# A change to a kernel

A Trainium2 kernel in Tile for eight cores. Each change is traced through the code before it is run; then its result is given, and at the end why.

## The inputs

From the reference program:

~~~python
kernel_name = 'mk_seq_preln_d1_jaxref_r8_c805de'
~~~

The reference program's inputs, by name, type and shape, before any split over the cores:

~~~text
L0_attn_x: bfloat16 [8, 512, 128]
L0_attn_ln0_g: bfloat16 [128]
L0_attn_ln0_b: bfloat16 [128]
L0_attn_ln1_g: bfloat16 [128]
L0_attn_ln1_b: bfloat16 [128]
L0_attn_time_decay: bfloat16 [128]
L0_attn_time_first: bfloat16 [128]
L0_attn_tm_k: bfloat16 [128]
L0_attn_tm_v: bfloat16 [128]
L0_attn_tm_r: bfloat16 [128]
L0_attn_Wk: bfloat16 [128, 128]
L0_attn_Wv: bfloat16 [128, 128]
L0_attn_Wr: bfloat16 [128, 128]
L0_attn_Wo: bfloat16 [128, 128]
L0_attn_cm_k: bfloat16 [128]
L0_attn_cm_r: bfloat16 [128]
L0_attn_Wck: bfloat16 [128, 512]
L0_attn_Wcv: bfloat16 [512, 128]
L0_attn_Wcr: bfloat16 [128, 128]
L0_ffn_ln1_g: bfloat16 [128]
L0_ffn_ln1_b: bfloat16 [128]
L0_ffn_ln2_g: bfloat16 [128]
L0_ffn_ln2_b: bfloat16 [128]
L0_ffn_Wq: bfloat16 [128, 128]
L0_ffn_Wk: bfloat16 [128, 128]
L0_ffn_Wv: bfloat16 [128, 128]
L0_ffn_Wo: bfloat16 [128, 128]
L0_ffn_Wg: bfloat16 [128, 8]
L0_ffn_W1: bfloat16 [8, 128, 512]
L0_ffn_b1: bfloat16 [8, 512]
L0_ffn_W2: bfloat16 [8, 512, 128]
L0_ffn_b2: bfloat16 [8, 128]
~~~

## The kernel

This version passes the check below. Lines that stand in the diff are not repeated here, as marked.

~~~python
import concourse.bass as bass
import concourse.tile as tile
from concourse import mybir
from concourse.masks import make_identity
from concourse.libnrt import PhysicalAddress, get_dma_mask_from_physical, logical_to_physical_core_id
F32 = mybir.dt.float32
BF = mybir.dt.bfloat16
HF = mybir.dt.float16
ACT = mybir.ActivationFunctionType
ALU = mybir.AluOpType
T, C, FF, E, H = 512, 128, 512, 8, 16
EPS = 1e-5
SHIFT = 40.0
def input_shard_spec():
    return {"L0_attn_x": (("core_a", "core_b", "hbm"), None, None)}
def kernel(tc, ins, outs):
    nc = tc.nc
    V, S, G, P = nc.vector, nc.scalar, nc.gpsimd, nc.tensor
    A = lambda n: ins["L0_attn_" + n]
    Fn = lambda n: ins["L0_ffn_" + n]
    out = outs[0]
    with tc.sbuf_pool(name="w", bufs=1) as wp, tc.sbuf_pool(name="a", bufs=1) as ap:
        def wt(shape, dt=BF, name=None):
            return wp.tile(shape, dt, name=name)
        def at(shape, dt=BF, name=None):
            return ap.tile(shape, dt, name=name)
        S.preload_act_table_set("natural_log_exp_and_others")
        xtok = at([128, 4, 128], BF, "xtok")
        names = [("a", "ln0_g"), ("a", "ln0_b"), ("a", "tm_k"), ("a", "tm_v"), ("a", "tm_r"),
                 ("a", "time_decay"), ("a", "time_first")]
        names2 = [("a", "ln1_g"), ("a", "ln1_b"), ("a", "cm_k"), ("a", "cm_r"),
                  ("f", "ln1_g"), ("f", "ln1_b"), ("f", "ln2_g"), ("f", "ln2_b")]
        NV, NV2 = len(names), len(names2)
# ... lines 34 to 40 stand in the diff
        make_identity(nc, ident[:])
        def load(name, src, shape, eng):
            t = wt(shape, BF, name)
            eng.dma_start(out=t[:], in_=src)
            return t
        wk = load("wk", A("Wk")[:], [128, 128], nc.scalar)
        wv = load("wv", A("Wv")[:], [128, 128], nc.sync)
        wr = load("wr", A("Wr")[:], [128, 128], nc.sync)
        wo = load("wo", A("Wo")[:], [128, 128], G)
        for i in range(NV2):
            (nc.sync if i % 2 else G).dma_start(out=vrow2[i:i + 1, :], in_=src[names2[i]][:].unsqueeze(0))
        wck = load("wck", A("Wck")[:], [128, 512], nc.sync)
        wcr = load("wcr", A("Wcr")[:], [128, 128], G)
        wcv = load("wcv", A("Wcv")[:].rearrange("(c p) d -> p c d", p=128), [128, 4, 128], nc.sync)
        fq = load("fq", Fn("Wq")[:], [128, 128], nc.sync)
        fk = load("fk", Fn("Wk")[:], [128, 128], nc.sync)
        fv = load("fv", Fn("Wv")[:], [128, 128], nc.sync)
        fo = load("fo", Fn("Wo")[:], [128, 128], nc.sync)
        fg = load("fg", Fn("Wg")[:], [128, 8], nc.sync)
        b2 = load("b2", Fn("b2")[:], [8, 128], nc.sync)
        b1r = load("b1r", Fn("b1")[:].rearrange("e (c p) -> (e c) p", p=128), [32, 128], nc.sync)
# ... lines 62 to 76 stand in the diff
        vec2 = wt([128, 8], F32, "vec2")
        hm = wt([128, 4], F32, "hm")
        b1t = wt([128, 32], F32, "b1t")
        ctxT = at([128, 512], HF, "ctxT")
# ... lines 81 to 109 stand in the diff
                V.bn_stats(out=st0[:, n, :], in_=xtok[:, n, :])
            for n in range(4):
                V.bn_aggr(out=mv0[:, n, :], in_=st0[:, n, :])
            lr0 = at([128, 2, 4], F32, "lr0")
            r0 = at([128, 2, 4], F32, "r0")
# ... lines 115 to 405 stand in the diff
                    if rank:
                        pa = PhysicalAddress.from_phys(phys[0], node_id=arm.node_id_4)
                        cc.remote_dma(every[:, rank, fs], yo[:, fs], remote_sem=cc.sems[f], pid=pa.pnc,
                                      routing_id=pa.rid,
                                      dma_engine_mask=get_dma_mask_from_physical(phys[rank], phys[0]))
                    else:
                        if f == 0:
# ... lines 413 to 418 stand in the diff
~~~

## The check

Each version is built for the chip and then run in the instruction-level simulator with its race detector on. The run must end, and the outputs must be finite and agree with the reference within bounds. A version can fail by a data race, a semaphore race, a deadlock, NaN or inf, wrong values, a read of memory that it has not written, or a refusal by the build. The simulator fills memory that was never written with NaN and refuses most reads of bytes that still belong to an earlier tile. Tile gives a tile its slot at its first write; tiles of one tag take their slots in the order in which the code first writes them, while other ready work may be reordered; a deadlock over slots is found when the kernel is built.

## Change 1, to the kernel above

~~~diff
--- before.py
+++ after.py
@@ -34,7 +34,7 @@
         vrow = wt([NV, 128], BF, "vrow")
         vrow2 = wt([NV2, 128], BF, "vrow2")
         src = {sn: (A(sn[1]) if sn[0] == "a" else Fn(sn[1])) for sn in names + names2}
-        nc.sync.dma_start(out=xtok[:], in_=A("x")[0].rearrange("(p n) c -> p n c", p=128))
+        nc.sync.dma_start(out=xtok[:].rearrange("p (f k) c -> p f k c", f=2), in_=A("x")[0].rearrange("(f p k) c -> p f k c", f=2, k=2))
         for i in range(NV):
             (nc.sync if i % 2 else nc.scalar).dma_start(out=vrow[i:i + 1, :], in_=src[names[i]][:].unsqueeze(0))
         ident = wt([128, 128], BF, "ident")
@@ -62,15 +62,15 @@
         w1 = load("w1", Fn("W1")[:].rearrange("e d f -> d e f"), [128, 8, 512], nc.sync)
         w2 = load("w2", Fn("W2")[:].rearrange("e (c p) d -> p e c d", p=128), [128, 8, 4, 128], nc.sync)
         identh = wt([128, 128], HF, "identh")
-        V.tensor_copy(out=identh[:], in_=ident[:])
         cm = wt([128, 128], BF, "cm")
         jm = wt([128, 128], BF, "jm")
         G.memset(jm[:], 1.0 / 128)
-        V.tensor_tensor(out=cm[:], in0=ident[:], in1=jm[:], op=ALU.subtract)
         eps1 = wt([128, 1], F32, "eps1")
         G.memset(eps1[:], EPS)
         eps2 = wt([128, 1], F32, "eps2")
         G.memset(eps2[:], EPS * EPS)
+        c30 = wt([128, 1], F32, "c30")
+        G.memset(c30[:], 30.0)
         every = at([128, 8, 512], BF, "every")
         G.memset(every[:], 0.0)
         vec = wt([128, 8], F32, "vec")
@@ -81,29 +81,12 @@
         xmT = at([128, 512], HF, "xmT")
         xl2 = at([128, 512], HF, "xl2")
         qT = at([128, 512], HF, "qT")
+        kf = at([128, 512], HF, "kf")
         km = at([128, 4, 512], HF, "km")
         vaug = at([128, 4, 16, 9], HF, "vaug")
         with tc.psum_pool(name="pm", bufs=8) as pm:
             def ps(shape=(128, 512), dt=F32):
                 return pm.tile(list(shape), dt, name="ps")
-            V.tensor_reduce(out=hm[:], in_=ident[:].rearrange("p (g j d) -> p j g d", g=4, j=4),
-                            axis=mybir.AxisListType.XY, op=ALU.add)
-            def stats(xc, tag):
-                sq = at([128, 512], BF, "sq" + tag)
-                S.activation(out=sq[:], in_=xc[:], func=ACT.Square)
-                var = ps()
-                P.matmul(var[:], lhsT=jm[:], rhs=sq[:], start=True, stop=True)
-                return var
-            def rstd(var, tag, scale, epst):
-                lv = at([128, 512], F32, "lv" + tag)
-                S.activation(out=lv[:], in_=var[:], func=ACT.Ln, bias=epst[:], scale=scale)
-                r = at([128, 512], F32, "rs" + tag)
-                S.activation(out=r[:], in_=lv[:], func=ACT.Exp, scale=-0.5)
-                return r
-            def affine(dst, xc, r, g, b, tag):
-                xh = at([128, 512], HF, "xh" + tag)
-                V.tensor_tensor(out=xh[:], in0=xc[:], in1=r[:], op=ALU.mult)
-                V.tensor_scalar(out=dst, in0=xh[:], scalar1=g, scalar2=b, op0=ALU.mult, op1=ALU.add)
             st0 = at([128, 4, 6], F32, "st0")
             mv0 = at([128, 4, 2], F32, "mv0")
             for n in range(4):
@@ -115,291 +98,363 @@
             S.activation(out=lr0[:, 0, :], in_=mv0[:, :, 1], func=ACT.Ln, bias=eps2[:], scale=1.0 + EPS)
             S.activation(out=lr0[:, 1, :], in_=mv0[:, :, 1], func=ACT.Ln, bias=eps1[:], scale=1.0)
             S.activation(out=r0[:], in_=lr0[:], func=ACT.Exp, scale=-0.5)
-            xbt = at([128, 4, 128], HF, "xbt")
-            xlt = at([128, 4, 128], HF, "xlt")
-            px = ps((128, 4, 128), HF)
-            for n in range(4):
-                V.tensor_scalar(out=xbt[:, n, :], in0=xtok[:, n, :], scalar1=mv0[:, n, 0:1],
-                                scalar2=r0[:, 0, n:n + 1], op0=ALU.subtract, op1=ALU.mult)
-                P.transpose(px[:, n, :], xbt[:, n, :], identh[:])
+            V.tensor_copy(out=identh[:], in_=ident[:])
             pv = ps((128, 8), BF)
             P.transpose(pv[:, :NV], vrow[:], ident[:NV, :NV])
             V.tensor_copy(out=vec[:, :NV], in_=pv[:, :NV])
             col = {sn: vec[:, i:i + 1] for i, sn in enumerate(names)}
             col.update({sn: vec2[:, i:i + 1] for i, sn in enumerate(names2)})
+            xbt = at([128, 4, 128], HF, "xbt")
+            xlt = at([128, 4, 128], HF, "xlt")
             xa = at([128, 514], HF, "xa")
             G.memset(xa[:, 0:2], 0.0)
-            V.tensor_scalar(out=xa[:, 2:514].rearrange("c (p n) -> c n p", n=4), in0=px[:],
-                            scalar1=col[("a", "ln0_g")], scalar2=col[("a", "ln0_b")], op0=ALU.mult, op1=ALU.add)
+            for f in range(2):
+                px = ps((128, 2, 128), HF)
+                for k in range(2):
+                    n = 2 * f + k
+                    V.tensor_scalar(out=xbt[:, n, :], in0=xtok[:, n, :], scalar1=mv0[:, n, 0:1],
+                                    scalar2=r0[:, 0, n:n + 1], op0=ALU.subtract, op1=ALU.mult)
+                    P.transpose(px[:, k, :], xbt[:, n, :], identh[:])
+                V.tensor_scalar(out=xa[:, 2 + 256 * f:258 + 256 * f].rearrange("c (p k) -> c k p", k=2), in0=px[:],
+                                scalar1=col[("a", "ln0_g")], scalar2=col[("a", "ln0_b")], op0=ALU.mult, op1=ALU.add)
+            def mixw(w, t, n, tag, eng):
+                wa = wt([128, n], HF, "wa" + tag)
+                wb = wt([128, n], HF, "wb" + tag)
+                eng.tensor_scalar(out=wa[:], in0=w[:], scalar1=t, scalar2=None, op0=ALU.mult)
+                eng.tensor_tensor(out=wb[:], in0=w[:], in1=wa[:], op=ALU.subtract)
+                return wa, wb
+            dw = wt([128, 1], F32, "dw")
+            S.activation(out=dw[:], in_=col[("a", "time_decay")], func=ACT.Exp)
+            V.tensor_scalar(out=dw[:], in0=dw[:], scalar1=-1.0, scalar2=None, op0=ALU.mult)
+            wka, wkb = mixw(wk, col[("a", "tm_k")], 128, "k", V)
+            wva, wvb = mixw(wv, col[("a", "tm_v")], 128, "v", G)
+            wra, wrb = mixw(wr, col[("a", "tm_r")], 128, "r", G)
+            def hv(t, f, o=0):
+                return t[:, o + 256 * f:o + 256 * f + 256]
+            def mix2(wa, wb, x, f, pt):
+                P.matmul(pt, lhsT=wa, rhs=hv(x, f, 2), start=True, stop=False)
+                P.matmul(pt, lhsT=wb, rhs=hv(x, f, 1), start=False, stop=True)
+            pp = at([128, 512], F32, "pp")
+            ar = at([128, 4, 512], HF, "ar")
+            gg = at([128, 512], F32, "gg")
+            G.memset(ar[:, 0, 0:1], 0.0)
+            G.memset(gg[:, 0:1], 0.0)
+            ku = at([128, 512], F32, "ku")
+            e1 = at([128, 512], F32, "e1")
+            e2 = at([128, 512], HF, "e2")
+            ff = at([128, 2, 512], HF, "ff")
+            vb = at([128, 512], HF, "vb")
+            sr = at([128, 512], F32, "sr")
+            srh = at([128, 512], HF, "srh")
+            ab = at([128, 2, 514], HF, "ab")
+            G.memset(ab[:, :, 0:2], 0.0)
+            ev = at([128, 512], HF, "ev")
+            fv2 = at([128, 512], HF, "fv2")
+            den = at([128, 512], HF, "den")
+            ld = at([128, 512], F32, "ld")
+            rd = at([128, 512], HF, "rd")
+            num = at([128, 512], HF, "num")
+            rwkv = at([128, 512], HF, "rwkv")
+            kp, vp, rp = [None] * 2, [None] * 2, [None] * 2
+            HH = range(2)
+            for f in HH:
+                kp[f] = ps((128, 256))
+                mix2(wka[:], wkb[:], xa, f, kp[f][:])
+                V.tensor_tensor_scan(out=hv(pp, f), data0=dw[:].broadcast_to([128, 256]), data1=kp[f][:],
+                                     initial=-1e38 if f == 0 else pp[:, 255:256], op0=ALU.add, op1=ALU.max)
+                lo = 1 if f == 0 else 256
+                hi = 256 * f + 256
+                S.activation(out=hv(ku, f), in_=kp[f][:], func=ACT.Identity, bias=col[("a", "time_first")])
+                V.scalar_tensor_tensor(out=ar[:, 0, lo:hi], in0=pp[:, lo - 1:hi - 1], scalar=dw[:], in1=pp[:, lo:hi],
+                                       op0=ALU.add, op1=ALU.subtract)
+                S.activation(out=hv(e1, f), in_=hv(ar[:, 0, :], f), func=ACT.Exp)
+                V.tensor_tensor(out=hv(ar[:, 1, :], f), in0=kp[f][:], in1=hv(pp, f), op=ALU.subtract)
+                S.activation(out=hv(e2, f), in_=hv(ar[:, 1, :], f), func=ACT.Exp)
+                G.tensor_tensor(out=gg[:, lo:hi], in0=ku[:, lo:hi], in1=pp[:, lo - 1:hi - 1], op=ALU.subtract)
+                vp[f] = ps((128, 256))
+                mix2(wva[:], wvb[:], xa, f, vp[f][:])
+                S.activation(out=hv(vb, f), in_=vp[f][:], func=ACT.Copy)
+                V.tensor_tensor_scan(out=hv(ab[:, 1, :], f, 2), data0=hv(e1, f), data1=hv(e2, f),
+                                     initial=0.0 if f == 0 else ab[:, 1, 257:258], op0=ALU.mult, op1=ALU.add)
+                V.tensor_tensor(out=hv(ev, f), in0=hv(e2, f), in1=hv(vb, f), op=ALU.mult)
+                V.tensor_tensor_scan(out=hv(ab[:, 0, :], f, 2), data0=hv(e1, f), data1=hv(ev, f),
+                                     initial=0.0 if f == 0 else ab[:, 0, 257:258], op0=ALU.mult, op1=ALU.add)
+                V.tensor_scalar(out=hv(ar[:, 2, :], f), in0=hv(gg, f), scalar1=-1.0, scalar2=0.0, op0=ALU.mult, op1=ALU.min)
+                V.tensor_scalar(out=hv(ar[:, 3, :], f), in0=hv(gg, f), scalar1=0.0, scalar2=None, op0=ALU.min)
+                fsl = slice(256 * f, hi)
+                S.activation(out=ff[:, :, fsl], in_=ar[:, 2:4, fsl], func=ACT.Exp)
+                G.tensor_tensor(out=hv(fv2, f), in0=ff[:, 1, fsl], in1=hv(vb, f), op=ALU.mult)
+                V.tensor_tensor(out=hv(den, f), in0=ff[:, 0, fsl], in1=hv(ab[:, 1, :], f, 1), op=ALU.mult)
+                V.tensor_tensor(out=hv(den, f), in0=hv(den, f), in1=ff[:, 1, fsl], op=ALU.add)
+                S.activation(out=hv(ld, f), in_=hv(den, f), func=ACT.Ln)
+                S.activation(out=hv(rd, f), in_=hv(ld, f), func=ACT.Exp, scale=-1.0)
+                rp[f] = ps((128, 256))
+                mix2(wra[:], wrb[:], xa, f, rp[f][:])
+                S.activation(out=hv(sr, f), in_=rp[f][:], func=ACT.Relu, bias=c30[:])
+                S.activation(out=hv(sr, f), in_=hv(sr, f), func=ACT.Exp, scale=-1.0, bias=c30[:])
+                S.activation(out=hv(sr, f), in_=hv(sr, f), func=ACT.Ln, bias=1.0)
+                S.activation(out=hv(srh, f), in_=hv(sr, f), func=ACT.Exp, scale=-1.0)
+                V.tensor_tensor(out=hv(num, f), in0=ff[:, 0, fsl], in1=hv(ab[:, 0, :], f, 1), op=ALU.mult)
+                V.tensor_tensor(out=hv(num, f), in0=hv(num, f), in1=hv(fv2, f), op=ALU.add)
+                V.tensor_tensor(out=hv(num, f), in0=hv(num, f), in1=hv(srh, f), op=ALU.mult)
+                V.tensor_tensor(out=hv(rwkv, f), in0=hv(num, f), in1=hv(rd, f), op=ALU.mult)
             for n in range(4):
                 G.tensor_scalar(out=xlt[:, n, :], in0=xtok[:, n, :], scalar1=mv0[:, n, 0:1],
                                 scalar2=r0[:, 1, n:n + 1], op0=ALU.subtract, op1=ALU.mult)
-            def mixw(w, t, n, tag):
-                wa = wt([128, n], HF, "wa" + tag)
-                wb = wt([128, n], HF, "wb" + tag)
-                G.tensor_scalar(out=wa[:], in0=w[:], scalar1=t, scalar2=None, op0=ALU.mult)
-                G.tensor_tensor(out=wb[:], in0=w[:], in1=wa[:], op=ALU.subtract)
-                return wa, wb
-            wka, wkb = mixw(wk, col[("a", "tm_k")], 128, "k")
-            wva, wvb = mixw(wv, col[("a", "tm_v")], 128, "v")
-            wra, wrb = mixw(wr, col[("a", "tm_r")], 128, "r")
             pv2 = ps((128, 8), BF)
             P.transpose(pv2[:], vrow2[:], ident[:NV2, :NV2])
             V.tensor_copy(out=vec2[:], in_=pv2[:])
-            wcka, wckb = mixw(wck, col[("a", "cm_k")], 512, "ck")
-            wcra, wcrb = mixw(wcr, col[("a", "cm_r")], 128, "cr")
             wom = wt([128, 1], F32, "wom")
             V.tensor_reduce(out=wom[:], in_=wo[:], axis=mybir.AxisListType.X, op=ALU.add)
             V.tensor_scalar(out=wom[:], in0=wom[:], scalar1=-1.0 / 128, scalar2=None, op0=ALU.mult)
             woc = wt([128, 128], HF, "woc")
             V.tensor_scalar(out=woc[:], in0=wo[:], scalar1=wom[:], scalar2=None, op0=ALU.add)
-            dw = wt([128, 1], F32, "dw")
-            S.activation(out=dw[:], in_=col[("a", "time_decay")], func=ACT.Exp)
-            V.tensor_scalar(out=dw[:], in0=dw[:], scalar1=-1.0, scalar2=None, op0=ALU.mult)
-            def mix2(wa, wb, x, pt):
-                P.matmul(pt, lhsT=wa, rhs=x[:, 2:514], start=True, stop=False)
-                P.matmul(pt, lhsT=wb, rhs=x[:, 1:513], start=False, stop=True)
-            kp, vp, rp = ps(), ps(), ps()
-            mix2(wka[:], wkb[:], xa, kp[:])
-            mix2(wva[:], wvb[:], xa, vp[:])
-            mix2(wra[:], wrb[:], xa, rp[:])
-            pp = at([128, 512], F32, "pp")
-            ar = at([128, 4, 512], HF, "ar")
-            gg = at([128, 512], HF, "gg")
-            G.memset(ar[:, 0, 0:1], 0.0)
-            G.memset(gg[:, 0:1], 0.0)
-            V.tensor_tensor_scan(out=pp[:], data0=dw[:].broadcast_to([128, 512]), data1=kp[:],
-                                 initial=-1e38, op0=ALU.add, op1=ALU.max)
-            V.scalar_tensor_tensor(out=ar[:, 0, 1:512], in0=pp[:, 0:511], scalar=dw[:], in1=pp[:, 1:512],
-                                   op0=ALU.add, op1=ALU.subtract)
-            V.tensor_tensor(out=ar[:, 1, :], in0=kp[:], in1=pp[:], op=ALU.subtract)
-            e1 = at([128, 512], F32, "e1")
-            e2 = at([128, 512], HF, "e2")
-            S.activation(out=e1[:], in_=ar[:, 0, :], func=ACT.Exp)
-            S.activation(out=e2[:], in_=ar[:, 1, :], func=ACT.Exp)
-            V.scalar_tensor_tensor(out=gg[:, 1:512], in0=kp[:, 1:512], scalar=col[("a", "time_first")],
-                                   in1=pp[:, 0:511], op0=ALU.add, op1=ALU.subtract)
-            V.tensor_scalar(out=ar[:, 2, :], in0=gg[:], scalar1=-1.0, scalar2=0.0, op0=ALU.mult, op1=ALU.min)
-            V.tensor_scalar(out=ar[:, 3, :], in0=gg[:], scalar1=0.0, scalar2=None, op0=ALU.min)
-            ff = at([128, 2, 512], HF, "ff")
-            S.activation(out=ff[:], in_=ar[:, 2:4, :], func=ACT.Exp)
-            vb = at([128, 512], HF, "vb")
-            S.activation(out=vb[:], in_=vp[:], func=ACT.Copy)
-            er = at([128, 512], F32, "er")
-            S.activation(out=er[:], in_=rp[:], func=ACT.Exp, scale=-1.0)
-            sr = at([128, 512], F32, "sr")
-            V.tensor_scalar(out=sr[:], in0=er[:], scalar1=1e13, scalar2=1.0, op0=ALU.min, op1=ALU.add)
-            ab = at([128, 2, 514], HF, "ab")
-            G.memset(ab[:, :, 0:2], 0.0)
-            V.tensor_tensor_scan(out=ab[:, 1, 2:514], data0=e1[:], data1=e2[:], initial=0.0, op0=ALU.mult, op1=ALU.add)
-            ev = at([128, 512], HF, "ev")
-            V.tensor_tensor(out=ev[:], in0=e2[:], in1=vb[:], op=ALU.mult)
-            V.tensor_tensor_scan(out=ab[:, 0, 2:514], data0=e1[:], data1=ev[:], initial=0.0, op0=ALU.mult, op1=ALU.add)
-            den = at([128, 512], HF, "den")
-            V.tensor_tensor(out=den[:], in0=ff[:, 0, :], in1=ab[:, 1, 1:513], op=ALU.mult)
-            V.tensor_tensor(out=den[:], in0=den[:], in1=ff[:, 1, :], op=ALU.add)
-            dsr = at([128, 512], F32, "dsr")
-            V.tensor_tensor(out=dsr[:], in0=den[:], in1=sr[:], op=ALU.mult)
-            ld = at([128, 512], F32, "ld")
-            S.activation(out=ld[:], in_=dsr[:], func=ACT.Ln)
-            rd = at([128, 512], F32, "rd")
-            S.activation(out=rd[:], in_=ld[:], func=ACT.Exp, scale=-1.0)
-            num = at([128, 512], HF, "num")
-            fv2 = at([128, 512], HF, "fv2")
-            V.tensor_tensor(out=fv2[:], in0=ff[:, 1, :], in1=vb[:], op=ALU.mult)
-            V.tensor_tensor(out=num[:], in0=ff[:, 0, :], in1=ab[:, 0, 1:513], op=ALU.mult)
-            V.tensor_tensor(out=num[:], in0=num[:], in1=fv2[:], op=ALU.add)
-            rwkv = at([128, 512], HF, "rwkv")
-            V.tensor_tensor(out=rwkv[:], in0=num[:], in1=rd[:], op=ALU.mult)
-            x1c = ps()
-            P.matmul(x1c[:], lhsT=woc[:], rhs=rwkv[:], start=True, stop=False)
-            xx1 = ps()
-            P.matmul(xx1[:], lhsT=wo[:], rhs=rwkv[:], start=True, stop=False)
-            for n in range(4):
-                tv = lambda t: t[:].rearrange("c (p n) -> c n p", n=4)[:, n, :]
-                P.matmul(tv(x1c), lhsT=xlt[:, n, :], rhs=identh[:], start=False, stop=(n == 3))
-            for n in range(4):
-                P.matmul(tv(xx1), lhsT=xlt[:, n, :], rhs=identh[:], start=False, stop=False)
-                P.matmul(tv(xx1), lhsT=xtok[:, n, :], rhs=ident[:], start=False, stop=(n == 3))
-            xx1s = at([128, 512], F32, "xx1s")
-            S.activation(out=xx1s[:], in_=xx1[:], func=ACT.Copy)
-            var1 = stats(x1c, "1")
-            r1 = rstd(var1, "1", 1.0, eps1)
+            wcra, wcrb = mixw(wcr, col[("a", "cm_r")], 128, "cr", G)
+            wcka, wckb = mixw(wck, col[("a", "cm_k")], 512, "ck", G)
+            V.tensor_reduce(out=hm[:], in_=ident[:].rearrange("p (g j d) -> p j g d", g=4, j=4),
+                            axis=mybir.AxisListType.XY, op=ALU.add)
+            V.tensor_tensor(out=cm[:], in0=ident[:], in1=jm[:], op=ALU.subtract)
+            sq = at([128, 512], BF, "sq")
+            lv = at([128, 512], F32, "lv")
+            rs = at([128, 2, 512], F32, "rs")
+            xh = at([128, 512], HF, "xh")
             xcm = at([128, 514], HF, "xcm")
             G.memset(xcm[:, 0:2], 0.0)
-            affine(xcm[:, 2:514], x1c, r1, col[("a", "ln1_g")], col[("a", "ln1_b")], "1")
-            rrp = ps()
-            mix2(wcra[:], wcrb[:], xcm, rrp[:])
-            er2 = at([128, 512], F32, "er2")
-            S.activation(out=er2[:], in_=rrp[:], func=ACT.Exp, scale=-1.0)
-            V.tensor_scalar(out=er2[:], in0=er2[:], scalar1=1e13, scalar2=1.0, op0=ALU.min, op1=ALU.add)
-            S.activation(out=er2[:], in_=er2[:], func=ACT.Ln)
+            s2 = at([128, 512], F32, "s2")
             sg = at([128, 512], HF, "sg")
-            S.activation(out=sg[:], in_=er2[:], func=ACT.Exp, scale=-1.0)
-            kv = ps()
             kk = at([128, 4, 512], HF, "kk")
-            for c in range(4):
-                kc = ps()
-                mix2(wcka[:, c * 128:(c + 1) * 128], wckb[:, c * 128:(c + 1) * 128], xcm, kc[:])
-                if c % 2 == 0:
-                    S.activation(out=kk[:, c, :], in_=kc[:], func=ACT.Relu)
-                    V.tensor_tensor(out=kk[:, c, :], in0=kk[:, c, :], in1=kk[:, c, :], op=ALU.mult)
-                else:
-                    V.tensor_scalar(out=kk[:, c, :], in0=kc[:], scalar1=0.0, scalar2=None, op0=ALU.max)
-                    S.activation(out=kk[:, c, :], in_=kk[:, c, :], func=ACT.Square)
-                P.matmul(kv[:], lhsT=wcv[:, c, :], rhs=kk[:, c, :], start=(c == 0), stop=(c == 3))
             rk = at([128, 512], F32, "rk")
-            V.tensor_tensor(out=rk[:], in0=kv[:], in1=sg[:], op=ALU.mult)
-            V.tensor_tensor(out=xmT[:], in0=rk[:], in1=xx1s[:], op=ALU.add)
-            xc2 = ps()
-            P.matmul(xc2[:], lhsT=cm[:], rhs=xmT[:], start=True, stop=True)
-            var2 = stats(xc2, "2")
-            rB2 = rstd(var2, "2b", 1.0 + EPS, eps2)
-            rA2 = rstd(var2, "2a", 1.0, eps1)
             hT = at([128, 512], HF, "hT")
-            affine(hT[:], xc2, rB2, col[("f", "ln1_g")], col[("f", "ln1_b")], "2")
-            V.tensor_tensor(out=xl2[:], in0=xc2[:], in1=rA2[:], op=ALU.mult)
-            qp, kp2, vp2 = ps(), ps(), ps((128, 4, 128))
-            P.matmul(qp[:], lhsT=fq[:], rhs=hT[:], start=True, stop=True)
-            P.matmul(kp2[:], lhsT=fk[:], rhs=hT[:], start=True, stop=True)
-            S.activation(out=qT[:], in_=qp[:], func=ACT.Copy)
-            for j in range(4):
-                if j % 2 == 0:
-                    V.tensor_scalar(out=km[:, j, :], in0=kp2[:], scalar1=hm[:, j:j + 1], scalar2=None, op0=ALU.mult)
-                else:
-                    S.activation(out=km[:, j, :], in_=kp2[:], func=ACT.Copy, scale=hm[:, j:j + 1])
-            for n in range(4):
-                P.matmul(vp2[:, n, :], lhsT=hT[:, n * 128:(n + 1) * 128], rhs=fv[:], start=True, stop=True)
             G.memset(vaug[:], 1.0)
-            for n in range(4):
-                V.tensor_copy(out=vaug[:, n, :, 0:8], in_=vp2[:, n, :].rearrange("p (h d) -> p h d", d=8))
+            def var_of(xc, f):
+                S.activation(out=hv(sq, f), in_=xc, func=ACT.Square)
+                var = ps((128, 256))
+                P.matmul(var[:], lhsT=jm[:], rhs=hv(sq, f), start=True, stop=True)
+                return var
+            def rstd(var, f, i, scale, epst):
+                S.activation(out=hv(lv, f), in_=var[:], func=ACT.Ln, bias=epst[:], scale=scale)
+                S.activation(out=hv(rs[:, i, :], f), in_=hv(lv, f), func=ACT.Exp, scale=-0.5)
+            for f in HH:
+                tv = lambda t, k: t[:].rearrange("c (p k) -> c k p", k=2)[:, k, :]
+                x1c = ps((128, 256))
+                P.matmul(x1c[:], lhsT=woc[:], rhs=hv(rwkv, f), start=True, stop=False)
+                xx1 = ps((128, 256))
+                for k in range(2):
+                    P.matmul(tv(x1c, k), lhsT=xlt[:, 2 * f + k, :], rhs=identh[:], start=False, stop=(k == 1))
+                P.matmul(xx1[:], lhsT=wo[:], rhs=hv(rwkv, f), start=True, stop=False)
+                for k in range(2):
+                    P.matmul(tv(xx1, k), lhsT=xlt[:, 2 * f + k, :], rhs=identh[:], start=False, stop=False)
+                    P.matmul(tv(xx1, k), lhsT=xtok[:, 2 * f + k, :], rhs=ident[:], start=False, stop=(k == 1))
+                var1 = var_of(x1c[:], f)
+                rstd(var1, f, 0, 1.0, eps1)
+                V.tensor_tensor(out=hv(xh, f), in0=x1c[:], in1=hv(rs[:, 0, :], f), op=ALU.mult)
+                V.tensor_scalar(out=hv(xcm, f, 2), in0=hv(xh, f), scalar1=col[("a", "ln1_g")],
+                                scalar2=col[("a", "ln1_b")], op0=ALU.mult, op1=ALU.add)
+                kv = ps((128, 256))
+                for c in range(4):
+                    kc = ps((128, 256))
+                    mix2(wcka[:, c * 128:(c + 1) * 128], wckb[:, c * 128:(c + 1) * 128], xcm, f, kc[:])
+                    S.activation(out=hv(kk[:, c, :], f), in_=kc[:], func=ACT.Relu)
+                    V.tensor_tensor(out=hv(kk[:, c, :], f), in0=hv(kk[:, c, :], f), in1=hv(kk[:, c, :], f), op=ALU.mult)
+                    P.matmul(kv[:], lhsT=wcv[:, c, :], rhs=hv(kk[:, c, :], f), start=(c == 0), stop=(c == 3))
+                rrp = ps((128, 256))
+                mix2(wcra[:], wcrb[:], xcm, f, rrp[:])
+                S.activation(out=hv(s2, f), in_=rrp[:], func=ACT.Relu, bias=c30[:])
+                S.activation(out=hv(s2, f), in_=hv(s2, f), func=ACT.Exp, scale=-1.0, bias=c30[:])
+                S.activation(out=hv(s2, f), in_=hv(s2, f), func=ACT.Ln, bias=1.0)
+                S.activation(out=hv(sg, f), in_=hv(s2, f), func=ACT.Exp, scale=-1.0)
+                V.tensor_tensor(out=hv(rk, f), in0=kv[:], in1=hv(sg, f), op=ALU.mult)
+                V.tensor_tensor(out=hv(xmT, f), in0=hv(rk, f), in1=xx1[:], op=ALU.add)
+                xc2 = ps((128, 256))
+                P.matmul(xc2[:], lhsT=cm[:], rhs=hv(xmT, f), start=True, stop=True)
+                var2 = var_of(xc2[:], f)
+                rstd(var2, f, 0, 1.0 + EPS, eps2)
+                V.tensor_tensor(out=hv(xh, f), in0=xc2[:], in1=hv(rs[:, 0, :], f), op=ALU.mult)
+                V.tensor_scalar(out=hv(hT, f), in0=hv(xh, f), scalar1=col[("f", "ln1_g")],
+                                scalar2=col[("f", "ln1_b")], op0=ALU.mult, op1=ALU.add)
+                kp2, qp, vp2 = ps((128, 256)), ps((128, 256)), ps((128, 2, 128))
+                P.matmul(kp2[:], lhsT=fk[:], rhs=hv(hT, f), start=True, stop=True)
+                P.matmul(qp[:], lhsT=fq[:], rhs=hv(hT, f), start=True, stop=True)
+                S.activation(out=hv(kf, f), in_=kp2[:], func=ACT.Copy)
+                V.tensor_copy(out=hv(qT, f), in_=qp[:])
+                for j in range(4):
+                    V.tensor_scalar(out=hv(km[:, j, :], f), in0=hv(kf, f), scalar1=hm[:, j:j + 1], scalar2=None,
+                                    op0=ALU.mult)
+                for k in range(2):
+                    n = 2 * f + k
+                    P.matmul(vp2[:, k, :], lhsT=hT[:, n * 128:(n + 1) * 128], rhs=fv[:], start=True, stop=True)
+                V.tensor_copy(out=vaug[:, 2 * f:2 * f + 2, :, 0:8], in_=vp2[:].rearrange("p n (h d) -> p n h d", d=8))
+                rstd(var2, f, 1, 1.0, eps1)
+                V.tensor_tensor(out=hv(xl2, f), in0=xc2[:], in1=hv(rs[:, 1, :], f), op=ALU.mult)
         zz = wt([1, 512], BF, "zz")
         G.memset(zz[:], 0.0)
-        with tc.psum_pool(name="pc", bufs=1) as pc, tc.psum_pool(name="psc", bufs=3) as psc, \
-                tc.sbuf_pool(name="et", bufs=4) as ep:
-            ctx = [pc.tile([128, 2, 16, 9], F32, name="ctx%d" % i, padded_shape=[128, 512]) if False else
-                   pc.tile([128, 2, 16, 9], F32, name="ctx%d" % i) for i in range(2)]
-            for i in range(2):
-                P.matmul(ctx[i][:].rearrange("p a h d -> p (a h d)"), lhsT=zz[:, 0:128], rhs=zz[:, 0:288],
-                         start=True, stop=False, skip_group_check=True)
-            for j in range(4):
-                for gp in range(2):
-                    for kt in range(4):
-                        sp = psc.tile([128, 2, 512], F32, name="sp")
-                        for gi in range(2):
-                            g = gp * 2 + gi
-                            P.matmul(sp[:, gi, :], lhsT=km[32 * g:32 * g + 32, j, kt * 128:(kt + 1) * 128],
-                                     rhs=qT[32 * g:32 * g + 32, :], start=True, stop=True,
-                                     tile_position=(32 * g, 0))
-                        et = ep.tile([128, 2, 512], BF, name="et")
-                        S.activation(out=et[:], in_=sp[:], func=ACT.Exp, scale=8.0 ** -0.5, bias=-SHIFT)
-                        for gi in range(2):
-                            h = 4 * (gp * 2 + gi) + j
-                            for qt in range(4):
-                                P.matmul(ctx[qt // 2][:, qt % 2, h, :], lhsT=et[:, gi, qt * 128:(qt + 1) * 128],
-                                         rhs=vaug[:, kt, h, :], start=False, stop=(kt == 3),
-                                         skip_group_check=True)
-            rz = at([128, 4, 16], F32, "rz")
-            ctok = at([128, 4, 128], HF, "ctok")
-            for i in range(2):
-                V.reciprocal(out=rz[:, 2 * i:2 * i + 2, :], in_=ctx[i][:, :, :, 8])
-                V.tensor_tensor(out=ctok[:, 2 * i:2 * i + 2, :].rearrange("p a (h d) -> p (a h) d", d=8),
-                                in0=ctx[i][:, :, :, 0:8].rearrange("p a h d -> p (a h) d"),
-                                in1=rz[:, 2 * i:2 * i + 2, :].rearrange("p a h -> p (a h)").unsqueeze(2).broadcast_to([128, 32, 8]),
+        ones = wt([128, 1], BF, "ones")
+        G.memset(ones[:], 1.0)
+        def tk(t, f, k):
+            return t[:, 256 * f:256 * f + 256].rearrange("c (p k) -> c k p", k=2)[:, k, :]
+        rz = at([128, 4, 16], F32, "rz")
+        ctok = at([128, 4, 128], HF, "ctok")
+        st2 = at([128, 4, 6], F32, "st2")
+        mv2 = at([128, 4, 2], F32, "mv2")
+        r2 = at([128, 4, 1], F32, "r2")
+        ve = at([128, 4, 1], F32, "ve")
+        mh = wt([128, 4, 1], F32, "mh")
+        G.memset(mh[:], -0.5)
+        xh2 = at([128, 4, 128], HF, "xh2")
+        mT = at([128, 512], HF, "mT")
+        top = at([128, 4, 8], F32, "top")
+        ts = at([128, 4], F32, "ts")
+        lgs = at([128, 4, 8], F32, "lgs")
+        dl = at([128, 4, 8], F32, "dl")
+        mk = at([128, 4, 8], F32, "mk")
+        gate = at([128, 4, 8], F32, "gate")
+        gateb = at([128, 4, 8], HF, "gateb")
+        gT = at([8, 4, 128], HF, "gT")
+        acc = at([128, 4, 128], F32, "acc")
+        yo = at([128, 512], BF, "yo")
+        ok = at([128, 2, 32], F32, "ok")
+        okc = at([128, 2], F32, "okc")
+        okb = at([128, 2], BF, "okb")
+        flag = at([1, 1], mybir.dt.int32, "flag")
+        with tc.psum_pool(name="psc", bufs=2) as psc, tc.psum_pool(name="pcx", bufs=2) as pcx, \
+                tc.psum_pool(name="pps", bufs=2) as pps, tc.sbuf_pool(name="et", bufs=4) as ep, \
+                tc.sbuf_pool(name="hh", bufs=8) as hp:
+            def sc2():
+                return psc.tile([128, 2, 512], F32, name="sc")
+            def ph(shape, dt=F32):
+                return pps.tile(list(shape), dt, name="ph")
+            ctx = []
+            for f in range(2):
+                c = pcx.tile([128, 512], F32, name="ctx")
+                P.matmul(c[:, 0:288], lhsT=zz[:, 0:128], rhs=zz[:, 0:288], start=True, stop=False, skip_group_check=True)
+                ctx.append(c[:, 0:288].rearrange("p (a h d) -> p a h d", a=2, h=16))
+            def att(f, j, kt):
+                sp = sc2()
+                spv = sp[:].rearrange("p a (b q) -> p (a b) q", b=2)
+                for g in range(4):
+                    P.matmul(spv[:, g, :], lhsT=km[32 * g:32 * g + 32, j, kt * 128:(kt + 1) * 128],
+                             rhs=qT[32 * g:32 * g + 32, 256 * f:256 * f + 256], start=True, stop=True,
+                             tile_position=(32 * g, 0))
+                et = ep.tile([128, 4, 256], BF, name="et")
+                S.activation(out=et[:], in_=spv, func=ACT.Exp, scale=8.0 ** -0.5, bias=-SHIFT)
+                for g in range(4):
+                    ev_ = et[:, g, :].rearrange("p (q k) -> p k q", k=2)
+                    for k in range(2):
+                        P.matmul(ctx[f][:, k, 4 * g + j, :], lhsT=ev_[:, k, :], rhs=vaug[:, kt, 4 * g + j, :],
+                                 start=False, stop=(kt == 3), skip_group_check=True)
+            def post_a(f, cx):
+                ns = slice(2 * f, 2 * f + 2)
+                V.reciprocal(out=rz[:, ns, :], in_=cx[:, :, :, 8])
+                V.tensor_tensor(out=ctok[:, ns, :].rearrange("p a (h d) -> p (a h) d", d=8),
+                                in0=cx[:, :, :, 0:8].rearrange("p a h d -> p (a h) d"),
+                                in1=rz[:, ns, :].rearrange("p a h -> p (a h)").unsqueeze(2).broadcast_to([128, 32, 8]),
                                 op=ALU.mult)
-        with tc.psum_pool(name="pn", bufs=4) as pn, tc.psum_pool(name="py", bufs=3) as py, \
-                tc.sbuf_pool(name="hh", bufs=8) as hp:
-            def ps2(shape=(128, 512), dt=F32):
-                return pn.tile(list(shape), dt, name="ps2")
-            pb = ps2((128, 32), BF)
+                pct = ph((128, 256), HF)
+                for k in range(2):
+                    P.transpose(pct[:, k * 128:(k + 1) * 128], ctok[:, 2 * f + k, :], identh[:])
+                V.tensor_copy(out=ctxT[:, 256 * f:256 * f + 256], in_=pct[:])
+                x2 = ph((128, 2, 128))
+                for k in range(2):
+                    P.matmul(x2[:, k, :], lhsT=tk(xl2, f, k), rhs=identh[:], start=True, stop=False)
+                    P.matmul(x2[:, k, :], lhsT=ctxT[:, 256 * f + 128 * k:256 * f + 128 * k + 128], rhs=fo[:],
+                             start=False, stop=True)
+                    V.bn_stats(out=st2[:, 2 * f + k, :], in_=x2[:, k, :])
+                for k in range(2):
+                    V.bn_aggr(out=mv2[:, 2 * f + k, :], in_=st2[:, 2 * f + k, :])
+                V.tensor_scalar(out=ve[:, ns, :], in0=mv2[:, ns, 1:2], scalar1=EPS, scalar2=None, op0=ALU.add)
+                G.tensor_tensor(out=r2[:, ns, :], in0=ve[:, ns, :], in1=mh[:, ns, :], op=ALU.pow)
+                pm2 = ph((128, 2, 128), HF)
+                for k in range(2):
+                    n = 2 * f + k
+                    V.tensor_scalar(out=xh2[:, n, :], in0=x2[:, k, :], scalar1=mv2[:, n, 0:1], scalar2=r2[:, n, :],
+                                    op0=ALU.subtract, op1=ALU.mult)
+                    P.transpose(pm2[:, k, :], xh2[:, n, :], identh[:])
+                V.tensor_scalar(out=mT[:, 256 * f:256 * f + 256], in0=pm2[:].rearrange("c k p -> c (k p)"),
+                                scalar1=col[("f", "ln2_g")], scalar2=col[("f", "ln2_b")], op0=ALU.mult, op1=ALU.add)
+                lg = ph((128, 2, 8))
+                for k in range(2):
+                    n = 2 * f + k
+                    P.matmul(lg[:, k, :], lhsT=mT[:, n * 128:n * 128 + 128], rhs=fg[:], start=True, stop=True)
+                V.tensor_copy(out=lgs[:, ns, :], in_=lg[:])
+                for k in range(2):
+                    V.max(out=top[:, 2 * f + k, :], in_=lgs[:, 2 * f + k, :])
+                V.tensor_tensor(out=ts[:, ns], in0=top[:, ns, 0], in1=top[:, ns, 1], op=ALU.add)
+                V.scalar_tensor_tensor(out=dl[:, ns, :], in0=lgs[:, ns, :], scalar=-2.0,
+                                       in1=ts[:, ns].unsqueeze(2).broadcast_to([128, 2, 8]), op0=ALU.mult, op1=ALU.add)
+                V.tensor_tensor(out=mk[:, ns, :], in0=lgs[:, ns, :],
+                                in1=top[:, ns, 1].unsqueeze(2).broadcast_to([128, 2, 8]), op=ALU.is_ge)
+                return x2
+            def post_b(f, x2, tanh):
+                ns = slice(2 * f, 2 * f + 2)
+                if tanh:
+                    S.activation(out=dl[:, ns, :], in_=dl[:, ns, :], func=ACT.Tanh, scale=-0.5)
+                    V.tensor_scalar(out=dl[:, ns, :], in0=dl[:, ns, :], scalar1=0.5, scalar2=0.5, op0=ALU.mult, op1=ALU.add)
+                else:
+                    V.tensor_scalar(out=dl[:, ns, :], in0=dl[:, ns, :], scalar1=30.0, scalar2=None, op0=ALU.min)
+                    S.activation(out=dl[:, ns, :], in_=dl[:, ns, :], func=ACT.Exp)
+                    V.tensor_scalar(out=dl[:, ns, :], in0=dl[:, ns, :], scalar1=1.0, scalar2=None, op0=ALU.add)
+                    V.reciprocal(out=dl[:, ns, :], in_=dl[:, ns, :])
+                V.tensor_tensor(out=gate[:, ns, :], in0=dl[:, ns, :], in1=mk[:, ns, :], op=ALU.mult)
+                V.tensor_copy(out=gateb[:, ns, :], in_=gate[:, ns, :])
+                pg = ph((8, 2, 128), HF)
+                for k in range(2):
+                    P.transpose(pg[:, k, :], gateb[:, 2 * f + k, :], identh[:])
+                V.tensor_copy(out=gT[:, ns, :], in_=pg[:])
+                pr = ph((128, 2, 128))
+                for k in range(2):
+                    P.matmul(pr[:, k, :], lhsT=tk(xl2, f, k), rhs=identh[:], start=True, stop=False)
+                    P.matmul(pr[:, k, :], lhsT=ctxT[:, 256 * f + 128 * k:256 * f + 128 * k + 128], rhs=fo[:],
+                             start=False, stop=False)
+                    P.matmul(pr[:, k, :], lhsT=tk(xmT, f, k), rhs=identh[:], start=False, stop=False)
+                    P.matmul(pr[:, k, :], lhsT=gT[:, 2 * f + k, :], rhs=b2[:], start=False, stop=True)
+                V.tensor_copy(out=acc[:, ns, :], in_=pr[:])
+            def expert(e, fs, last):
+                w = 256 * len(fs)
+                lo = 256 * fs[0]
+                hts = []
+                for c in range(4):
+                    if c % 2 == 0:
+                        h1 = sc2()
+                    P.matmul(h1[:, c % 2, 0:w], lhsT=w1[:, e, c * 128:(c + 1) * 128], rhs=mT[:, lo:lo + w], start=True, stop=True)
+                    ht = hp.tile([128, 512], BF, name="ht")
+                    S.activation(out=ht[:, 0:w], in_=h1[:, c % 2, 0:w], func=ACT.Gelu_apprx_tanh,
+                                 bias=b1t[:, e * 4 + c:e * 4 + c + 1])
+                    hts.append(ht)
+                yp = pcx.tile([128, 512], F32, name="ctx")[:].rearrange("p (n c) -> p n c", n=4)
+                for n in range(2 * len(fs)):
+                    for c in range(4):
+                        P.matmul(yp[:, n, :], lhsT=hts[c][:, n * 128:n * 128 + 128], rhs=w2[:, e, c, :],
+                                 start=(c == 0), stop=(c == 3))
+                for n in range(2 * len(fs)):
+                    m = 2 * fs[0] + n
+                    V.scalar_tensor_tensor(out=(yo[:, m * 128:(m + 1) * 128] if m // 2 in last else acc[:, m, :]),
+                                           in0=yp[:, n, :], scalar=gate[:, m, e:e + 1],
+                                           in1=acc[:, m, :], op0=ALU.mult, op1=ALU.add)
+            pb = ph((128, 32), BF)
             P.transpose(pb[:], b1r[:], ident[:32, :32])
             V.tensor_copy(out=b1t[:], in_=pb[:])
-            pct = ps2((128, 512), HF)
-            for n in range(4):
-                P.transpose(pct[:, n * 128:(n + 1) * 128], ctok[:, n, :], identh[:])
-            V.tensor_copy(out=ctxT[:], in_=pct[:])
-            fom = wt([128, 1], F32, "fom")
-            V.tensor_reduce(out=fom[:], in_=fo[:], axis=mybir.AxisListType.X, op=ALU.add)
-            V.tensor_scalar(out=fom[:], in0=fom[:], scalar1=-1.0 / 128, scalar2=None, op0=ALU.mult)
-            foc = wt([128, 128], HF, "foc")
-            V.tensor_scalar(out=foc[:], in0=fo[:], scalar1=fom[:], scalar2=None, op0=ALU.add)
-            x2c = ps2()
-            P.matmul(x2c[:], lhsT=ident[:], rhs=xl2[:], start=True, stop=False)
-            P.matmul(x2c[:], lhsT=foc[:], rhs=ctxT[:], start=False, stop=True)
-            sq = at([128, 512], BF, "sq3")
-            S.activation(out=sq[:], in_=x2c[:], func=ACT.Square)
-            var = ps2()
-            P.matmul(var[:], lhsT=jm[:], rhs=sq[:], start=True, stop=True)
-            lv = at([128, 512], F32, "lv3")
-            S.activation(out=lv[:], in_=var[:], func=ACT.Ln, bias=eps1[:])
-            r3 = at([128, 512], F32, "rs3")
-            S.activation(out=r3[:], in_=lv[:], func=ACT.Exp, scale=-0.5)
-            xh3 = at([128, 512], HF, "xh3")
-            V.tensor_tensor(out=xh3[:], in0=x2c[:], in1=r3[:], op=ALU.mult)
-            mT = at([128, 512], HF, "mT")
-            V.tensor_scalar(out=mT[:], in0=xh3[:], scalar1=col[("f", "ln2_g")], scalar2=col[("f", "ln2_b")],
-                            op0=ALU.mult, op1=ALU.add)
-            def tk(t, n):
-                f, k = divmod(n, 2)
-                return t[:, 256 * f:256 * f + 256].rearrange("c (p k) -> c k p", k=2)[:, k, :]
-            lg = ps2((128, 4, 8))
-            for n in range(4):
-                P.matmul(lg[:, n, :], lhsT=tk(mT, n), rhs=fg[:], start=True, stop=True)
-            lgs = at([128, 4, 8], F32, "lgs")
-            V.tensor_copy(out=lgs[:], in_=lg[:])
-            top = at([128, 4, 8], F32, "top")
-            for n in range(4):
-                V.max(out=top[:, n, :], in_=lgs[:, n, :])
-            ts = at([128, 4], F32, "ts")
-            V.tensor_tensor(out=ts[:], in0=top[:, :, 0], in1=top[:, :, 1], op=ALU.add)
-            dl = at([128, 4, 8], F32, "dl")
-            V.scalar_tensor_tensor(out=dl[:], in0=lgs[:], scalar=-2.0, in1=ts[:].unsqueeze(2).broadcast_to([128, 4, 8]),
-                                   op0=ALU.mult, op1=ALU.add)
-            mk = at([128, 4, 8], F32, "mk")
-            V.tensor_tensor(out=mk[:], in0=lgs[:], in1=top[:, :, 1].unsqueeze(2).broadcast_to([128, 4, 8]), op=ALU.is_ge)
-            V.tensor_scalar(out=dl[:], in0=dl[:], scalar1=30.0, scalar2=None, op0=ALU.min)
-            S.activation(out=dl[:], in_=dl[:], func=ACT.Exp)
-            V.tensor_scalar(out=dl[:], in0=dl[:], scalar1=1.0, scalar2=None, op0=ALU.add)
-            V.reciprocal(out=dl[:], in_=dl[:])
-            gate = at([128, 4, 8], F32, "gate")
-            V.tensor_tensor(out=gate[:], in0=dl[:], in1=mk[:], op=ALU.mult)
-            gateb = at([128, 4, 8], HF, "gateb")
-            V.tensor_copy(out=gateb[:], in_=gate[:])
-            gT = at([8, 4, 128], HF, "gT")
-            pg = ps2((8, 4, 128), HF)
-            for n in range(4):
-                P.transpose(pg[:, n, :], gateb[:, n, :], identh[:])
-            V.tensor_copy(out=gT[:], in_=pg[:])
-            pr = py.tile([128, 4, 128], F32, name="py")
-            for n in range(4):
-                P.matmul(pr[:, n, :], lhsT=tk(xmT, n), rhs=ident[:], start=True, stop=False)
-                P.matmul(pr[:, n, :], lhsT=tk(xl2, n), rhs=ident[:], start=False, stop=False)
-                P.matmul(pr[:, n, :], lhsT=tk(ctxT, n), rhs=fo[:], start=False, stop=False)
-                P.matmul(pr[:, n, :], lhsT=gT[:, n, :], rhs=b2[:], start=False, stop=True)
-            acc = at([128, 4, 128], F32, "acc")
-            V.tensor_copy(out=acc[:], in_=pr[:])
-            yo = at([128, 512], BF, "yo")
-            for e in range(8):
-                hts = []
-                for c in range(4):
-                    h1 = ps2()
-                    P.matmul(h1[:], lhsT=w1[:, e, c * 128:(c + 1) * 128], rhs=mT[:], start=True, stop=True)
-                    ht = hp.tile([128, 512], BF, name="ht")
-                    S.activation(out=ht[:], in_=h1[:], func=ACT.Gelu_apprx_tanh, bias=b1t[:, e * 4 + c:e * 4 + c + 1])
-                    hts.append(ht)
-                yp = py.tile([128, 4, 128], F32, name="py")
-                for n in range(4):
-                    for c in range(4):
-                        P.matmul(yp[:, n, :], lhsT=tk(hts[c], n), rhs=w2[:, e, c, :],
-                                 start=(c == 0), stop=(c == 3))
-                for n in range(4):
-                    V.scalar_tensor_tensor(out=(acc[:, n, :] if e < 7 else yo[:, n * 128:(n + 1) * 128]),
-                                           in0=yp[:, n, :], scalar=gate[:, n, e:e + 1],
-                                           in1=acc[:, n, :], op0=ALU.mult, op1=ALU.add)
+            steps = [(j, kt) for j in range(4) for kt in range(4)]
+            with tc.manual_schedule(engines={mybir.EngineType.Activation}):
+                for j, kt in steps:
+                    att(0, j, kt)
+                x20 = post_a(0, ctx[0])
+                for i, (j, kt) in enumerate(steps):
+                    if i == 9:
+                        post_b(0, x20, False)
+                    att(1, j, kt)
+                x21 = post_a(1, ctx[1])
+                expert(0, [0], [])
+                expert(1, [0], [])
+                post_b(1, x21, True)
+                for e in range(2, 8):
+                    expert(e, [0, 1], [0] if e == 7 else [])
+                expert(0, [1], [])
+                expert(1, [1], [1])
         with tc.collective(replica_groups=[list(range(8))], shared_outs=[every[:]], sems=2) as cc:
             for f in range(2):
                 fs = slice(256 * f, 256 * f + 256)
-                for arm in tc.SwitchCoreId([mybir.EngineType.Pool]):
+                ov = out[:].rearrange("r (f p k) c -> f p r (k c)", f=2, k=2)[f]
+                for arm in tc.SwitchCoreId([mybir.EngineType.Pool, mybir.EngineType.SP]):
                     rank = arm.logical % 8
                     base = arm.logical - rank
                     phys = [logical_to_physical_core_id(base + r, arm.node_id_4) for r in range(8)]
@@ -413,6 +468,5 @@
                             cc.wait_entry_barrier(synchronizes=[every[:]])
                         n = sum(bin(get_dma_mask_from_physical(p, phys[0])).count("1") for p in phys[1:])
                         cc.wait_inc(cc.sems[f], n, acquire=[every[:, :, fs]])
-                ov = out[:].rearrange("r (f p k) c -> f p r (k c)", f=2, k=2)[f]
-                nc.scalar.dma_start(out=ov[:, 0, :], in_=yo[:, fs])
-                nc.sync.dma_start(out=ov[:, 1:8, :], in_=every[:, 1:8, fs])
+                        nc.sync.dma_start(out=ov[:, 0, :], in_=yo[:, fs])
+                        nc.sync.dma_start(out=ov[:, 1:8, :], in_=every[:, 1:8, fs])
~~~

### Trace

1. Hunks in order.
   - `xtok` load: token index becomes 256f+2p+k.
   - Constants: `identh` and `cm` move later, `c30` is new.
   - Tile `kf` is new, and the helpers `stats`, `rstd` and `affine` are removed.
   - Time mix and channel mix split into halves f=0,1 on tag "ps" (8 slots).
   - Attention moves to pools `psc` (2×2 banks), `pcx` (2) and `pps` (2), with `sp` viewed as four 256-column groups.
   - Routing becomes `post_a`/`post_b`, and experts become `expert(e, fs, last)` under a manual schedule on Activation.
   - Collective: arms cover Pool and SP, and the output DMAs move into the rank-0 arm.

2. Token layout. `xtok[:, 2f+k, :]` holds token 256f+2p+k. `xa[:, 2 + 256 * f:258 + 256 * f]` with "c (p k) -> c k p" puts f=0,k=1,p=3 at column 2+7, and token 7 is 0+6+1. For f=1,k=0,p=0 the column is 258, token 256. The `tv` writes into `x1c` use the same stride. Layout agrees.

3. Does a half read state of the other half too early? For f=0, `lo`=1, `hi`=256; for f=1, `lo`=256, `hi`=512, reading `pp[:, 255:511]`. The pp scan for f=1 starts from `pp[:, 255:256]`. The ab scans start from `ab[:, 1, 257:258]` and `ab[:, 0, 257:258]`, and column 2+255=257 is the last of half 0. `den` reads from column 1+256f: 1 is memset, 257 is written by half 0. Column 0 of `ar[:,0]` and of `gg` is memset. The fp16 `initial` is a [P,1] operand, which the Vector engine reads at its own dtype. Every byte has its writer.

4. Shifted mixing: `hv(x, f, 1)` for f=0 reads columns 1..256, and `hv(x, f, 2)` reads 2..257. Column 1 is memset, and the rest belongs to half 0. For `xcm` the same holds, with `G.memset(xcm[:, 0:2], 0.0)`.

5. Sigmoid: `Relu(r+30)`, then `Exp(-x+30)`, is exp(-r) capped at e^30. `Ln(1+.)` and `Exp(-.)` give the sigmoid. `c30` is memset before use. At t=0 both `ff` are 1 and the previous sum is 0, so `den`=1 and the logarithm is finite.

6. Slots of "ps": can eight run out? In a half of the second loop the crowded point has `xc2`, `var2`, `kp2`, `qp`, `vp2`: five. Earlier, `xx1`, `kv`, `kc` and `rrp` make four. Releases depend only on earlier code, so no cycle forms.

7. Accumulation flags. `x1c` opens with `start=True` over all 256 columns, and the strided writes then add. `xx1` is in its own slot. In `x2`, `pr` and `yp`, each column group is finished before the next `start=True` clears the bits of the bank. `ctx` opens with a zero matmul over 288 columns, and all later writes have `start=False`. The sums survive.

8. Late pools: 4+2+2=8 banks. In `post_a`, `x2` and `pm2` overlap: two slots of "ph". `lg` takes the next slot after `pct`, `x2` and `pm2` in turn, all released by Vector reads. `post_b` takes `x2` as an argument but never reads it. In `expert`, `yp` needs `ctx[0]` released by `post_a(0)`, then `ctx[1]` by `post_a(1)`, both earlier in code. Activation in code order fits these, so a deadlock is not seen.

9. `att` against PSUM. `spv = sp[:].rearrange("p a (b q) -> p (a b) q", b=2)` has 256 fp32 = 1024 B per g. Group 0 is bytes 0..1023 and group 1 bytes 1024..2047, both in the first 2 KiB bank; groups 2 and 3 share the second. The matmul for g=0 has `tile_position=(0, 0)`, and g=1 has (32, 0). The old code wrote `sp[:, gi, :]` of 512 fp32, one bank for each row tile. Is there anything between g=0 and g=1? The loop issues the four matmuls back to back, and all four Activation reads come later as one instruction.

10. Does in-order TensorE issue close this? The Trainium skill's PSUM page says that two TensorE writes from different row tiles of one tiling mode into one bank and quadrant raise a collision, at four or more fp32 columns per matmul. Here there are 256 columns on all 128 output partitions. The TensorE page has matmuls in distinct row groups running together about 4 ns apart. Disjoint columns do not help, since the bank is the unit. Tile orders a pair on TensorE by queue only and leaves this case to the author. So first trip (j=0, kt=0) g=0/g=1 collide, as do g=2/g=3; the same holds at the middle trip (2,0) and the last (3,3). Nothing printed orders them.

11. Routing: `mT` columns are 256f+128k+p, so `ht` block n maps to m=2·fs[0]+n. `gate`, `acc` and `yo` agree, and "(k c)" in `ov` matches `yo[:, fs]`. Half 0 runs experts 0,1,2..7; half 1 runs 2..7,0,1. `yo` is written at e=7 and at e=1. `1/(1+exp(dl))` equals the tanh form with scale -0.5. `ht` beyond w=256 is neither written nor read.

12. Operand legality: Pool's `pow` takes `ve` and `mh`, both SBUF; `gg` and `fv2` inputs are SBUF. Whether Pool takes `pow` on two tensors the Trainium skill does not say. Vector reads at most one PSUM tensor in each new line: in `xmT`, `rk` is SBUF and `xx1` PSUM. `flag`, `ok`, `okc` and `okb` are never accessed.

13. Collective: the output DMAs now run only at rank 0. Other ranks formerly wrote zeros from `every` in rows 1..7, so useful output was rank 0's alone. `wait_inc` has `acquire=[every[:, :, fs]]` before the read. Part of the block is left out; the printed part shows the acquire ahead of the DMA.

14. Weighing: arithmetic, layout, slots and accumulation hold. The one fault found is the two row tiles sharing each bank of `sp`, present on every trip of `att`. The expected first failure is a PSUM bank conflict at the first `att`, provided that the race detector models row tiles; if it takes TensorE queue order as sufficient, the version would pass.

Verdict before the run: it fails with a data race (chance of passing: 48 in 100).

### Result

The version failed with a data race.

~~~text
concourse.bass_interp.WorkerRaceCondition: Worker process crashed during simulation: 1 (exit code 1), 2 (exit code 1), 3 (exit code 1), 4 (exit code 1), 5 (exit code 1), 6 (exit code 1), 7 (exit code 1), 8 (exit code 1)
Worker 1 raised bass_rust.PsumBankConflict: PSUM bank conflict (core 0): PE WRITE(sc_567) and the earlier PE WRITE(sc_567) both use PSUM bank 0, partitions 0-31, and nothing orders them: the earlier instruction is PE instruction #160 and engine PE is only synchronized with PE instructions through #152. PSUM collision: two Tensor Engine matmuls from different row tiles (stationary operands at SBUF partitions 0 and 32, tiling mode 32x128) write the same PSUM bank quadrant (partitions 0-127 and 0-127) without ordering. The PE array runs different row tiles of one tiling mode concurrently; on trn2 [cut]
Prior Instruction I-568 :  PE Matmult out=[dt.float32@sc_567_set:[[1024, 128], [1, 256]]] in=[dt.float16@qT_176_set:[[512, 32], [1, 256]], dt.float16@km_178_set:[[2048, 32], [1, 128]]] start_tensor_calc=True stop_tensor_calc=True tile_size=(32, 128) tile_position=(0, 0) ldweights=False  layer=timed_kernel
Current Instruction I-569 :  PE Matmult out=[dt.float32@sc_567_set+256:[[1024, 128], [1, 256]]] in=[dt.float16@qT_176_set+16384:[[512, 32], [1, 256]], dt.float16@km_178_set+65536:[[2048, 32], [1, 128]]] start_tensor_calc=True stop_tensor_calc=True tile_size=(32, 128) tile_position=(32, 0) ldweights=False  layer=timed_kernel
Prior Instruction Traceback:
File "kernel.py", line 439, in kernel
att(0, j, kt)
File "kernel.py", line 335, in att
P.matmul(spv[:, g, :], lhsT=km[32 * g:32 * g + 32, j, kt * 128:(kt + 1) * 128],
~~~

## Trying a fix

Steps 9 and 10 found it: I-568 is g=0 at position (0, 0), I-569 is g=1 at (32, 0), and their outputs `sc_567_set` and `+256` share bank 0. The repair gives each bank one row tile; pairing two key blocks of one g keeps two banks.

~~~diff
--- before.py
+++ after.py
@@ -332,15 +332,17 @@
                 sp = sc2()
                 spv = sp[:].rearrange("p a (b q) -> p (a b) q", b=2)
-                for g in range(4):
-                    P.matmul(spv[:, g, :], lhsT=km[32 * g:32 * g + 32, j, kt * 128:(kt + 1) * 128],
+                for s in range(4):
+                    g, t = 2 * (kt // 2) + s // 2, 2 * (kt % 2) + s % 2
+                    P.matmul(spv[:, s, :], lhsT=km[32 * g:32 * g + 32, j, t * 128:(t + 1) * 128],
                              rhs=qT[32 * g:32 * g + 32, 256 * f:256 * f + 256], start=True, stop=True,
                              tile_position=(32 * g, 0))
                 et = ep.tile([128, 4, 256], BF, name="et")
                 S.activation(out=et[:], in_=spv, func=ACT.Exp, scale=8.0 ** -0.5, bias=-SHIFT)
-                for g in range(4):
-                    ev_ = et[:, g, :].rearrange("p (q k) -> p k q", k=2)
+                for s in range(4):
+                    g, t = 2 * (kt // 2) + s // 2, 2 * (kt % 2) + s % 2
+                    ev_ = et[:, s, :].rearrange("p (q k) -> p k q", k=2)
                     for k in range(2):
-                        P.matmul(ctx[f][:, k, 4 * g + j, :], lhsT=ev_[:, k, :], rhs=vaug[:, kt, 4 * g + j, :],
-                                 start=False, stop=(kt == 3), skip_group_check=True)
+                        P.matmul(ctx[f][:, k, 4 * g + j, :], lhsT=ev_[:, k, :], rhs=vaug[:, t, 4 * g + j, :],
+                                 start=False, stop=(t == 3), skip_group_check=True)
             def post_a(f, cx):
                 ns = slice(2 * f, 2 * f + 2)
~~~

Each bank of `sp` now receives two matmuls of one row tile, and the second bank gets the neighbouring row tile. A reused slot still waits for the Activation read. The sixteen calls per j-and-kt sweep cover every g and key block once, with t=3 last for each head, and no space is added. The first fault stopped the run early, so wrong values or a race in routing, experts or the collective could still show. Chance of passing: 77 in 100.

The patched version passed the check.

The run confirms that no bank of `sp` receives two row tiles in one call of `att`, and that routing, experts and collective pass behind it; the patched version was not run on a chip. The patch cures the fault. One row tile for each bank was not the only repair: a wait between the two row tiles' writes would also meet the rule. The patch gives up one call serving all four g for one key block: a call now serves two g for two blocks. No other printed place needs the same mend.

## Why change 1 failed

The rule is the message's and that of the Trainium skill's page on PSUM: different row tiles of one tiling mode may not write one bank and quadrant at once. Before the change, `sp[:, gi, :]` gave each row tile a bank of its own. The skill page measured error 1004 on a chip at four or more fp32 columns per matmul, far fewer than here; these versions were not run on one.

The trace in hindsight. The verdict was right, though close to even odds. Steps 9 and 10 decided it, by the byte ranges, the two row tiles and the missing order. Step 14's doubt, "provided that the race detector models row tiles", is settled: it does. Step 13 is wrong in "Part of the block is left out": all lines of the collective's block are printed, in the kernel and the diff. Step 12 left Pool's `pow` open; the patched version keeps that line and passes, which settles it for the check only.

To carry over. Where matmuls from different row tiles of one tiling mode write PSUM, compute each output's byte range and partitions, and check that no two row tiles write the same 2 KiB bank in the same 32-partition quadrant without a wait or an explicit drain between them.
